# A change to a kernel

A Trainium2 kernel in raw Bass. Each change is traced through the code before it is run; then its result is given, and at the end why.

## The inputs

From the reference program:

~~~python
kernel_name = 'mk_decoder_preln_d1_seqx_r4_7ee32b'
~~~

The reference program's inputs, by name, type and shape:

~~~text
x: float32 [8, 512, 256]
ctx_1024: float32 [8, 512, 256]
L0_attn_Wq: float32 [16, 256, 16]
L0_attn_bq: float32 [16, 16]
L0_attn_Wk: float32 [16, 256, 16]
L0_attn_bk: float32 [16, 16]
L0_attn_Wv: float32 [16, 256, 16]
L0_attn_bv: float32 [16, 16]
L0_attn_Wo: float32 [256, 256]
L0_attn_bo: float32 [256]
L0_xattn_Wq: float32 [256, 256]
L0_xattn_bq: float32 [256]
L0_xattn_Wk: float32 [256, 256]
L0_xattn_bk: float32 [256]
L0_xattn_Wv: float32 [256, 256]
L0_xattn_bv: float32 [256]
L0_ffn_ln1_scale: float32 [256]
L0_ffn_ln1_shift: float32 [256]
L0_ffn_wq: float32 [256, 256]
L0_ffn_wk: float32 [256, 256]
L0_ffn_wv: float32 [256, 256]
L0_ffn_wo: float32 [256, 256]
L0_ffn_bo: float32 [256]
L0_ffn_ln2_scale: float32 [256]
L0_ffn_ln2_shift: float32 [256]
L0_ffn_gate_w: float32 [256, 8]
L0_ffn_w1: float32 [8, 256, 512]
L0_ffn_w2: float32 [8, 256, 512]
L0_ffn_w3: float32 [8, 512, 256]
~~~

## The kernel

This version passes the check below. Parts that the changes do not touch are left out, as marked.

~~~python
import math
from collections import Counter
from contextlib import ExitStack
import concourse.bass as bass
from concourse import mybir
ALU = mybir.AluOpType
ACT = mybir.ActivationFunctionType
AX_X = mybir.AxisListType.X
F32 = mybir.dt.float32
F32R = mybir.dt.float32r
BF16 = mybir.dt.bfloat16
I32 = mybir.dt.int32
U32 = mybir.dt.uint32
P = 128
NSEQ = 8
SEQ = 512
D = 256
KC = D // P
# ... lines 19 to 58 left out
PRO, FIRST, MID, LAST, DRAIN, TAIL = -1, 0, 1, NSEQ - 1, NSEQ, NSEQ + 1
def kind_of(c):
    return {-1: PRO, 0: FIRST, NSEQ - 1: LAST, NSEQ: DRAIN, NSEQ + 1: TAIL}.get(c, MID)
# ... lines 62 to 64 left out
def runs(kind, off):
    at = {PRO: -1, FIRST: 0, MID: 2, LAST: NSEQ - 1, DRAIN: NSEQ, TAIL: NSEQ + 1}[kind] + off
# ... lines 67 to 93 left out
ATT_HOOKS = {
# ... lines 95 to 105 left out
    (2, 1): [("mx1", 0, None), ("q0", 1, 0)],
# ... lines 107 to 162 left out
PARTS = ("q0", "k0", "q1", "k1")
# ... lines 164 to 166 left out
AHEAD_IN = 8 * 16
def attention_phase(nc, mem, rest, consts, x_sb, k_rows, values, name, w, x_dram=None, y_sb=None, out_dram=None, route=None, loads_ahead=()):
    first = x_dram is not None
# ... lines 170 to 174 left out
    with ExitStack() as ctx:
# ... lines 176 to 180 left out
        def sem(n):
            sems.append(nc.alloc_semaphore(name=f"{name}_{n}"))
            return sems[-1]
        def pair(n, shape):
            return [early(f"{n}_{part}", shape, F32R) for part in ("hi", "lo")]
        w_parts = [pair(n, [P, KC, D]) for n in ("wq", "wk", "wv")]
# ... lines 187 to 189 left out
        if not first:
            ln_scale, ln_shift = route["ln1_scale"], route["ln1_shift"]
# ... lines 192 to 197 left out
        hn = early("hn", [P, TT, D])
        assert mem.at == mem.start + HN_OFFSET + TT * D * 4
        ctx_tok = early("ctx_tok", [P, TT, D])
        probs = [early(f"probs{i}", [P, PT_OFF[TT]]) for i in range(2)]
        rest_both = sb("rest32", [P, 2, SEQ])
        rest32 = [rest_both[:, i, :] for i in range(2)]
        maxes = [sb(f"maxes{i}", [P, HG, TT]) for i in range(2)]
        max_parts = sb("max_parts", [P, P], BF16)
        max_rows = sb("max_rows", [2 * HG * TT, P], BF16)
        ctx_raw = sb("ctx_raw", [P, SEQ])
        bv_wide = ctx_raw[:, 0:KC * P].rearrange("p (c n) -> p c n", c=KC)
        sums = sb("sums", [P, TT, HG])
        if first:
            w_loaded = [probs[0][:, n * KC * D:(n + 1) * KC * D].rearrange("p (c n) -> p c n", c=KC) for n in range(3)]
        else:
            w_loaded, ahead_in = route["w_loaded"], route["ahead_in"]
        ctx_t = hn[:].rearrange("p t d -> p (t d)").rearrange("p (c n) -> p c n", c=KC)
        row_ps = [ctx.enter_context(nc.psum_tensor(f"{name}_row{i}", [P, SEQ], F32)) for i in range(ROW_BANKS)]
# ... lines 216 to 222 stand in the diff
        norm_done = ln_steps if first else sem("norm_done")
        part_high, mid_done, low_done = sem("part_high"), sem("mid_done"), sem("low_done")
        parts_out = [[sem(f"parts_out{i}{half}") for half in range(2)] for i in range(2)]
        rows_in = [sem(f"rows_in{g}") for g in range(NG)]
        row_scores, row_max = sem("row_scores"), sem("row_max")
        max_steps, max_out = sem("max_steps"), [sem(f"max_out{i}") for i in range(2)]
        max_in = [sem(f"max_in{g}") for g in range(NG)]
# ... lines 230 to 236 stand in the diff
        w_high, ht_high = sem("w_high"), sem("ht_high")
        bias_copied = None if first else sem("bias_copied")
        fold_steps = sem("fold_steps")
        QK_FOLDED, QK_BIAS, V_FOLDED, BIAS_DONE, FOLD_FULL = (0, 1, 0, 1, 2) if first else (1, 2, 3, 4, 5)
        stream_done, stream_out = (None, None) if first else (sem("stream_done"), sem("stream_out"))
        if not first:
            gate, ln2_scale, ln2_shift, next_row, row_of, one_hot, chosen = (
                route[n] for n in ("gate", "ln2_scale", "ln2_shift", "next_row", "row_of", "one_hot", "chosen"))
            logits, top, top_at, diff, ratio, expert_of, both, pair_w, base, picked, row_f = (
                route[n] for n in ("logits", "top", "top_at", "diff", "ratio", "expert_of", "both", "pair_w", "base", "picked", "row_f"))
            iota_e, iota_i, before_bf, ones_bf, ones, pad_at = (route[n] for n in ("iota_e", "iota_i", "before_bf", "ones_bf", "ones", "pad_at"))
            rstats, rmv, rvar, rroot, rneg = (route[n] for n in ("stats", "mv", "var", "root", "neg"))
            pad_row = ctx_raw[:, 0:ROW]
            made, set_up, route_steps, root_done, rows_normed, ratio_done = (
                sem(n) for n in ("made", "set_up", "route_steps", "root_done", "rows_normed", "ratio_done"))
            scattered = [sem(f"scattered{i}") for i in range(2)]
            pads_made, pads_done, pads_out, table_steps = (
                sem(n) for n in ("pads_made", "pads_done", "pads_out", "table_steps"))
# ... lines 255 to 259 left out
            def reached(b, step):
                return b * len(ROUTE_STEPS) + ROUTE_STEPS.index(step) + 1
# ... lines 262 to 277 left out
                back3 = (c, 0) if g == 3 else (c - 1, g + 1)
                pv = back3 if runs(kind, 0 if g == 3 else -1) else None
                yield g, row, key, pv
        def hooks(c, kind, g, step):
            for job, off, bank in table.get((g, step), []):
                if not first and c + off == 0 and job in AHEAD:
                    continue
                if 0 <= c + off < NSEQ and (job != "stats0" or c == -1):
                    turn = turns.before(c, job) if bank is not None else None
                    yield job, c + off, bank, turn
        def late_hooks(c, kind, g, at, lag, flush=True):
            if lag <= at < NU:
                yield from hooks(c, kind, g, at - lag)
            if at == (NU - 1 if flush else NU):
                for step in range(NU - lag, NU):
                    yield from hooks(c, kind, g, step)
        def tiles(c):
            return bass.ds(c * TT, TT)
# ... lines 296 to 302 stand in the diff
                def load_x(c, parity):
# ... lines 304 to 315 stand in the diff
                def store_parts(c, j, parity):
                    sp.wait_ge(low_done, c * 4 + (j + 1))
                    sp.dma_start(part_dram[parity, j].rearrange("s p t -> p s t"), parts[j][:]).then_inc(parts_out[parity][j // 2], 16)
                def load_rows(c, g, parity):
                    wait_apart(sp, parts_out[parity][g // 2], (c - parity) * 16 + 32, passed["sp"])
                    wait(sp, key_scores, ((c - 1) * NG + (g + 1)) * NU)
                    for rows, order, j0 in ((q_rows, QROWS, 0), (k_rows, KROWS, 1)):
                        src = part_dram[parity, j0 + g // 2 * 2]
                        for r, part in enumerate(order):
                            sp.dma_start(rows[g][r * DK:(r + 1) * DK, :, :],
                                         src[part, (g % 2) * 64:(g % 2) * 64 + 64, :].rearrange("(h d) t -> d h t", h=HG)
                                         ).then_inc(rows_in[g], 16)
                def load_low(e):
                    for i in range(2):
                        wait_apart(sp, scattered[i], (e + 2 - i) // 2 * 2 * TT * 16, passed["sp"])
                    sp.dma_start(route["out_w"][1][:, e].bitcast(F32).rearrange("p c n -> p (c n)"),
                                 out_split_dram[e, :, 1]).then_inc(low_in, 16)
                def body(c, kind, parity):
                    if first and kind in (PRO, FIRST):
                        for b in range(2, 4) if kind == PRO else range(4, NSEQ):
                            wait(sp, x_in[b % 2], b // 2 * 16)
                            load_x(b, b % 2)
                    for g, row, key, pv in slots(c, kind):
                        if (c, g) == (NSEQ, 1):
                            for dst, src, loaded in loads_ahead:
                                sp.dma_start(dst, src).then_inc(loaded, 16)
                        for step in range(NU):
# ... lines 343 to 360 left out
                            for job, b, bank, turn in late_hooks(c, kind, g, step, LAG_STORE, flush=False):
                                if job in PARTS:
                                    store_parts(b, PARTS.index(job), 1 - parity)
# ... lines 364 to 367 left out
                        for job, b, bank, turn in late_hooks(c, kind, g, NU, LAG_STORE, flush=False):
                            if job in PARTS:
                                store_parts(b, PARTS.index(job), 1 - parity)
# ... lines 371 to 380 left out
            def _(pe):
# ... lines 382 to 429 left out
                    if sem_ is not None:
                        mm.then_inc(sem_, 1)
                def fold_shift(which):
                    pe.wait_ge(ahead_in, AHEAD_IN)
                    for n in which:
                        for k in range(KC):
                            for kc in range(KC):
                                mm = pe.matmul(ctx_ps[:, n * KC + k:n * KC + k + 1], w_loaded[n][:, kc, k * P:(k + 1) * P],
                                               ln_shift[:, kc:kc + 1], start=(kc == 0), stop=(kc == KC - 1), skip_group_check=True)
                    mm.then_inc(fold_steps, 1)
                def body(c, kind, parity):
                    if kind == FIRST and first:
                        pe.wait_ge(ones_done, NG)
                    for g, row, key, pvg in slots(c, kind):
                        if kind == PRO and g == 2 and not first:
                            fold_shift((0, 1))
                        if kind == PRO and g == 3 and not first:
                            pe.wait_ge(fold_steps, QK_BIAS)
# ... lines 448 to 455 stand in the diff
                        for step in range(NU):
                            if row:
                                rows_unit(*row, step)
                            if key:
                                key_unit(*key, step)
                            if pvg and step in PV_AT:
                                pv(*pvg, PV_AT[step], parity if g == 3 else 1 - parity)
                            for job, b, bank, turn in hooks(c, kind, g, step):
                                if bank is None:
                                    continue
                                out, full = misc_ps[bank], misc_full[bank]
                                wait(pe, misc_free[bank], turn)
                                k = int(job[2]) if len(job) == 3 else int(job[1])
                                if job[:2] == "rt":
                                    pe.wait_ge(rows_normed, (b + 1) * 2)
                                    transposes(out, [rows_of(b)[:, t, k * P:(k + 1) * P] for t in range(TT)], full)
                                elif job == "gt0":
                                    pe.wait_ge(misc_free[1], turns.before(c, "rt1") + 1)
# ... lines 474 to 478 left out
                                elif job == "cn0":
                                    pe.wait_ge(made, 3)
                                    pe.wait_ge(route_steps, reached(b, "chosen"))
                                    flat = chosen[:].rearrange("p t e -> p (t e)")
                                    pe.matmul(out[:, 0:TT * E_N], before_bf[:], flat, start=True, stop=False, skip_group_check=True)
                                    for t in range(TT):
                                        for at in range(t + 1, TT + 1):
                                            mm = pe.matmul(out[:, at * E_N:(at + 1) * E_N], ones_bf[:], chosen[:, t, :], start=False,
                                                           stop=(t == TT - 1), skip_group_check=True)
                                    mm.then_inc(full, 1)
                                elif job[:2] == "ut":
                                    pe.wait_ge(ctx_out, b * NG + (k + 1))
                                    transposes(out, [ctx_raw[:, t * P:(t + 1) * P] for t in range(TT)], full)
                                elif job[:2] == "mt":
                                    pe.wait_ge(max_steps, (b * NG + (k + 1)) * 2)
                                    pe.transpose(out[:].bitcast(BF16)[:, 0:P], max_parts[:], ident_bf[:]).then_inc(full, 1)
                                elif job[:2] == "ht":
                                    if k == 0:
# ... lines 497 to 509 stand in the diff
                                elif job[:2] == "ct":
                                    transposes(out, [ctx_tok[:, t, k * P:(k + 1) * P] for t in range(TT)], full)
                                elif job[:2] == "wo":
                                    if k == 0:
                                        pe.wait_ge(misc_free[1], turns.before(c, "ct1") + 1)
                                    for t in range(2):
                                        product(out[:, t * D:(t + 1) * D], lambda kc: ctx_t[:, kc, (2 * k + t) * P:(2 * k + t + 1) * P],
                                                lambda kc: wo[:, kc, :], full if t == 1 else None)
                each_body(pe, body, last)
            @block.scalar
            def _(act):
# ... lines 521 to 531 stand in the diff
                            ins = act.activation(w_parts[n][0][:, kc, :], w_loaded[n][:, kc, :], ACT.Copy, scale=ln_scale[:, kc:kc + 1])
                    ins.then_inc(w_high, 1)
                def exp_unit(c, g, u):
                    kt, heads = KEY_UNITS[u]
                    n = SEQ - kt * P
                    if u == 0:
                        wait(act, pv_done, c * NG + (g - 1))
                    act.wait_ge(key_scores, (c * NG + g) * NU + (u + 1))
                    at = PT_OFF[kt] + heads[0] * n
                    act.activation(probs[g % 2][:, at:at + len(heads) * n], key_ps[(u + g) % 2][:, 0:len(heads) * n],
# ... lines 542 to 547 stand in the diff
                            for job, b, bank, turn in late_hooks(c, kind, g, step, LAG_ACT):
                                if job in ("nm0", "nm1"):
                                    act.wait_ge(root_done, (b + 1) * 2)
                                    for t in (0, 1) if job == "nm0" else (2, 3):
                                        row = rows_of(b)[:, t, 0:D]
                                        ins = act.activation(row, row, ACT.Identity, scale=rroot[:, t:t + 1], bias=rneg[:, t:t + 1])
                                    ins.then_inc(rows_normed, 1)
                                elif job == "ratio":
                                    act.wait_ge(route_steps, reached(b, "diff"))
                                    act.activation(ratio[:], diff[:], ACT.Exp).then_inc(ratio_done, 1)
                                if bank is None or job[:2] in ("ut", "wo", "gt", "cn"):
                                    continue
                                k = int(job[2]) if len(job) == 3 else int(job[1])
                                act.wait_ge(misc_full[bank], turn + 1)
                                src, free = misc_ps[bank], misc_free[bank]
                                if job[:2] == "rt":
                                    act.wait_ge(low_done, min(c + 1, NSEQ) * 4)
                                    act.activation(route_ht(k)[:], src[:], ACT.Identity, scale=ln2_scale[:, k:k + 1],
                                                   bias=ln2_shift[:, k:k + 1]).then_inc(free, 1)
# ... lines 567 to 575 left out
                                else:
                                    j = PARTS.index(job)
                                    if kind == PRO and job == "q0":
# ... lines 579 to 610 left out
            def _(dve):
                dve.memset(max_parts[:], 0.0).then_inc(setup_done, 1)
                if first:
# ... lines 614 to 616 left out
                    ins.then_inc(setup_done, 1)
                dve.wait_ge(setup_done, MEMSETS)
# ... lines 619 to 635 left out
                def ln_apply(b, n, src, dst):
                    dve.wait_ge(rstd_done, b * POWS + (n + 1))
                    for t in range(TT):
                        ins = dve.tensor_scalar(dst(t), src(t), mv[:, t, 0:1], rstd[:, t:t + 1], ALU.subtract, ALU.mult)
                    ins.then_inc(norm_done, 1)
                def split(b, bank, turn, j):
                    dve.wait_ge(part_high, b * 4 + (j + 1))
                    wait(dve, low_done, b * 4 + (j - 1))
                    dve.scalar_tensor_tensor(out=rest32[j % 2][:], in0=misc_ps[bank][:], scalar=bias[:, j % 2, j // 2:j // 2 + 1],
                                             in1=parts[j][:, 0, :], op0=ALU.add, op1=ALU.subtract).then_inc(misc_free[bank], 1)
                def max_to_parts(b, g):
# ... lines 647 to 652 left out
                    dve.tensor_tensor(max_parts[:, m:2 * m], mflat, max_parts[:, 0:m], ALU.subtract).then_inc(max_steps, 1)
                def off_two(c, b):
                    return b == c - 2
                def route_job(c, b, job):
# ... lines 657 to 668 left out
                    elif job == "rs2":
# ... lines 670 to 675 left out
                        dve.tensor_scalar(rneg[:], rmv[:, :, 0], -1.0, None, ALU.mult)
# ... lines 677 to 686 left out
                    elif job == "top_at":
# ... lines 688 to 691 left out
                        dve.tensor_tensor(diff[:], top[:, :, 1], top[:, :, 0], ALU.subtract).then_inc(route_steps, 1)
# ... lines 693 to 718 left out
                    elif job == "second":
                        after("first")
                        dve.tensor_tensor(pair_w[:, :, 1], pair_w[:, :, 0], ratio[:], ALU.mult).then_inc(route_steps, 1)
                    elif job == "scaled":
                        after("second")
                        dve.tensor_tensor(picked[:], one_hot[:], pair_w[:].unsqueeze(3).to_broadcast([P, TT, 2, E_N]),
                                          ALU.mult).then_inc(route_steps, 1)
# ... lines 726 to 728 left out
                    elif job == "picked":
                        dve.wait_ge(misc_free[0], turns.before(c, "cn0") + 1)
                        for k in range(2):
                            ins = dve.tensor_tensor(picked[:, :, k, :], one_hot[:, :, k, :], base[:], ALU.mult)
# ... lines 733 to 740 left out
                def make_table():
# ... lines 742 to 759 left out
                    done(dve.scalar_tensor_tensor(out=padded[:], in0=iota_e[:], scalar=-float(REGION), in1=nrow[:], op0=ALU.mult, op1=ALU.add))
                    done(dve.tensor_scalar(padded[:], padded[:], float(P - 1), None, ALU.add))
                    done(dve.tensor_copy(padded_i[:], padded[:]))
                    shift = P.bit_length() - 1
                    done(dve.tensor_scalar(padded_i[:], padded_i[:], shift, None, ALU.logical_shift_right))
                    done(dve.tensor_copy(n_tiles[:], padded_i[:]))
                    done(dve.tensor_tensor_scan(tiles_upto[:], ones[:], n_tiles[:], 0.0, ALU.mult, ALU.add))
                    done(dve.tensor_tensor(passed_tile, iota_t.unsqueeze(2).to_broadcast([1, MT + 1, E_N]),
                                           tiles_upto[0:1, :].unsqueeze(1).to_broadcast([1, MT + 1, E_N]), ALU.is_ge))
                    done(dve.tensor_scalar(padded[:], n_tiles[:], -float(P), float(REGION), ALU.mult, ALU.add))
                    done(dve.tensor_tensor(skipped, passed_tile, padded[0:1, :].unsqueeze(1).to_broadcast([1, MT + 1, E_N]), ALU.mult))
                    done(dve.tensor_reduce(tile_f, skipped, AX_X, ALU.add))
                    done(dve.scalar_tensor_tensor(out=tile_f, in0=iota_t, scalar=float(P), in1=tile_f, op0=ALU.mult, op1=ALU.add))
                    done(dve.tensor_scalar(tile_f, tile_f, float(PAD_TILE), None, ALU.min))
                    done(dve.tensor_copy(tile_row[:], tile_f))
                    done(dve.tensor_reduce(tile_f, passed_tile, AX_X, ALU.add))
                    done(dve.tensor_scalar(tile_f, tile_f, float(E_N - 1), None, ALU.min))
                    done(dve.tensor_copy(tile_expert[:], tile_f))
                if not first:
                    dve.wait_ge(made, 1)
                    dve.tensor_copy(iota_e[:], iota_i[:]).then_inc(set_up, 1)
                    dve.wait_ge(set_up, 1)
# ... lines 782 to 801 stand in the diff
                        if kind == PRO and g == (1 if first else 3):
                            if not first:
                                dve.wait_ge(fold_steps, V_FOLDED)
                                dve.tensor_copy(bias[:, 2, :], ctx_ps[:, 2 * KC:3 * KC]).then_inc(bias_copied, 1)
                                dve.wait_ge(bias_copied, 1)
                            dve.tensor_copy(bv_wide, bias[:, 2, :].unsqueeze(2).to_broadcast([P, KC, P])).then_inc(fold_steps, 1)
                        if kind == PRO and g == 3:
                            dve.wait_ge(fold_steps, FOLD_FULL)
                            dve.wait_ge(consts_in, C_ALL)
                            dve.tensor_tensor(bo_row[:], ctx_ps[:, 0:D], bo_row[:], ALU.add).then_inc(setup_done, 1)
                        for step in range(NU):
                            if row:
                                qt, heads = ROW_UNITS[step]
                                n = (qt + 1) * P
                                dve.wait_ge(row_scores, (c * NG + g) * NU + (step + 1))
                                dve.tensor_reduce(maxes[g % 2][:, heads[0]:heads[-1] + 1, qt],
                                                  row_ps[step % ROW_BANKS][:, 0:len(heads) * n].rearrange("p (h n) -> p h n", n=n),
                                                  AX_X, ALU.max, negate=True).then_inc(row_max, 1)
                            for job, b, bank, turn in late_hooks(c, kind, g, step, LAG_SPLIT):
                                if job in PARTS:
                                    split(b, bank, turn, PARTS.index(job))
                                elif job[:2] == "ht":
                                    k = int(job[2])
                                    dve.wait_ge(ht_high, b * 2 + (k + 1))
                                    dve.tensor_tensor(ht[1][:, k, :], misc_ps[bank][:], ht[0][:, k, :], ALU.subtract).then_inc(misc_free[bank], 1)
                            for job, b, bank, turn in hooks(c, kind, g, step):
# ... lines 828 to 844 left out
                                elif job == "norm1" and kind == PRO:
                                    ln_apply(b, 0, xt, lambda t: hn[:, t, :])
                                elif job[:2] == "ut":
# ... lines 848 to 852 left out
                                    dve.tensor_tensor(
                                        ctx_tok[:, :, k * HG * DK:(k + 1) * HG * DK].rearrange("p t (h n) -> p t h n", h=HG),
                                        src[:, :, :, 0:DK], sums[:].unsqueeze(3).to_broadcast([P, TT, HG, DK]),
                                        ALU.mult).then_inc(misc_free[bank], 1)
# ... lines 857 to 873 left out
            def _(pool):
# ... lines 875 to 887 left out
                def make_places():
                    pool.wait_ge(setup_done, MEMSETS + 3)
                    pool.wait_ge(fold_steps, V_FOLDED)
                    pool.iota(y_sb[:, :, PLACE].bitcast(I32), pattern=[[P, NT]], base=0, channel_multiplier=1).then_inc(made, 1)
                def route_job(c, b, job):
                    if job == "root":
# ... lines 894 to 896 left out
                        pool.tensor_tensor(rneg[:], rneg[:], rroot[:], ALU.mult).then_inc(root_done, 1)
# ... lines 898 to 911 left out
                def body(c, kind, parity):
                    for g, row, key, pvg in slots(c, kind):
                        if kind == PRO and g == 3 and not first:
# ... lines 915 to 917 left out
                        for step in range(NU):
# ... lines 919 to 926 left out
                            for job, b, bank, turn in hooks(c, kind, g, step):
                                if not first and b == c - 2:
                                    route_job(c, b, job)
                                elif job == "norm1":
                                    pool.wait_ge(ln_steps, (b - FROM) * LN_ALL + 3)
                                    pool.tensor_tensor(rstd[:], var_eps[:], minus_half[:].to_broadcast([P, TT]), ALU.pow).then_inc(rstd_done, 1)
                                    if kind != PRO:
                                        pool.tensor_tensor(hn[:], x_sb[:, tiles(b), :], mv[:, :, 0:1].to_broadcast([P, TT, D]),
                                                           ALU.subtract).then_inc(less_mean, 1)
                                elif job == "norm2" and kind != PRO:
                                    pool.wait_ge(rstd_done, (b - FROM) * POWS + 1)
                                    pool.wait_ge(less_mean, b)
                                    dst = hn[:] if first else y_sb[:, tiles(b), 0:D]
                                    pool.tensor_tensor(dst, hn[:], rstd[:].unsqueeze(2).to_broadcast([P, TT, D]), ALU.mult).then_inc(norm_done, 1)
                                elif job == "norm3" and not first:
                                    pool.wait_ge(rstd_done, (b - FROM) * POWS + 1)
                                    pool.tensor_tensor(var2[:], mv[:, :, 1], rstd[:], ALU.mult).then_inc(rstd_done, 1)
                                    pool.wait_ge(rstd_done, (b - FROM) * POWS + 2)
                                    pool.tensor_tensor(var2[:], var2[:], rstd[:], ALU.mult).then_inc(rstd_done, 1)
# ... lines 946 to 951 left out
                                    pool.tensor_tensor(hn[:], y_sb[:, tiles(b), 0:D], rstd2[:].unsqueeze(2).to_broadcast([P, TT, D]),
                                                       ALU.mult).then_inc(ln_steps, 1)
                                elif job == "bias":
                                    pool.wait_ge(setup_done, MEMSETS + 3 + 1)
# ... lines 956 to 959 left out
                            for job, b, bank, turn in late_hooks(c, kind, g, step, LAG_SPLIT):
                                if job in PARTS:
                                    j = PARTS.index(job)
# ... lines 963 to 965 left out
                                    pool.tensor_tensor(parts[j][:, 2, :], rest32[j % 2][:], parts[j][:, 1, :], ALU.subtract).then_inc(low_done, 1)
# ... lines 967 to 972 left out
    passed = {e: ctx.enter_context(nc.semaphore(f"passed_{e}")) for e in ("sp", "dve", "pool", "act")}
# ... lines 974 to 989 left out
CROSS_HOOKS = {
# ... lines 991 to 998 left out
    (3, 0): [("q0", 1, 1)],
# ... lines 1000 to 1010 left out
def cross_phase(nc, mem, rest, consts, x_sb, y_sb, w, ctx_dram, past_sems, w_hidden, w_out, split_dram, out_split_dram, route, w_next):
    ident, minus_half = consts["ident"], consts["minus_half"]
    with ExitStack() as ctx:
# ... lines 1014 to 1018 left out
        def psum(n, count):
            return [ctx.enter_context(nc.psum_tensor(f"cross_{n}{i}", [P, SEQ], F32)) for i in range(count)]
        def sem(n):
            return ctx.enter_context(nc.semaphore(f"cross_{n}"))
# ... lines 1023 to 1025 left out
        route["w_loaded"] = w_rows
        w_turned = [pair(f"{n}_turned", [P, KC, D]) for n in ("wq", "wk", "wv")]
# ... lines 1028 to 1045 left out
        bias_in, w_full, w_high, w_ready = sem("bias_in"), sem("w_full"), sem("w_high"), sem("w_ready")
# ... lines 1047 to 1054 left out
        BIAS_ALL = 3 * 16
        WHOLE, HALVES = 4, 3
# ... lines 1057 to 1087 left out
        with nc.Block() as block:
            @block.sync
            def _(sp):
                for src, dst in ((w["bq"], bq), (w["bk"], bk)):
                    sp.dma_start(dst[:], src.rearrange("(c p) -> p c", p=P),
                                 allow_slow_non_contiguous=True).then_inc(bias_in, 16)
                sp.dma_start(bv_row[:], w["bv"].rearrange("(o n) -> o n", o=1).to_broadcast([P, D])).then_inc(bias_in, 16)
                def load_whole(n):
                    wait(sp, whole_low, n - WHOLE + 1)
                    src = chunk_at(n)[0]
                    dst = whole[n % WHOLE]
                    if len(src.shape) == 3:
                        dst = dst.rearrange("p (c d) -> p c d", c=2)
                    sp.dma_start(dst, src).then_inc(whole_in[n % WHOLE], 16)
                def store_halves(n):
                    sp.wait_ge(whole_low, n + 1)
                    for k, dst in enumerate(chunk_at(n)[1]):
                        sp.dma_start(dst, halves[n % HALVES][k].bitcast(F32)).then_inc(halves_out[n % HALVES], 16)
                def load_ahead():
                    sp.wait_ge(w_full, 3)
                    for src, dst in zip((w_next["wq"], w_next["wk"], w_next["wv"]), w_rows):
                        sp.dma_start(dst, src.rearrange("(c p) n -> p c n", p=P)).then_inc(route["ahead_in"], 16)
                    for n in ("ln1_scale", "ln1_shift", "ln2_scale", "ln2_shift"):
                        sp.dma_start(route[n][:], w_next[n].rearrange("(c p) -> p c", p=P),
                                     allow_slow_non_contiguous=True).then_inc(route["ahead_in"], 16)
                    sp.dma_start(route["gate"][:], w_next["gate_w"].rearrange("(c p) n -> p c n", p=P)).then_inc(route["ahead_in"], 16)
# ... lines 1114 to 1129 left out
            def _(pe):
# ... lines 1131 to 1145 left out
                def body(c, kind, parity):
                    for qt, score, turn_, out_ in slots(c, kind):
                        for step in range(CROSS_STEPS):
                            if step == 0 and score:
                                n = c * TT + qt
                                if qt == 0:
                                    for need in ("q0", "q1", "k0", "k1"):
# ... lines 1153 to 1204 left out
            def _(act):
                for n, src in enumerate((misc_ps[0], misc_ps[1], score_ps[0])):
                    act.wait_ge(w_full, n + 1)
                    act.activation(w_turned[n][0][:].rearrange("p c n -> p (c n)"), src[:], ACT.Copy).then_inc(w_high, 1)
                act.wait_ge(bias_in, BIAS_ALL)
                def body(c, kind, parity):
                    for qt, score, turn_, out_ in slots(c, kind):
                        for step in range(CROSS_STEPS):
# ... lines 1213 to 1221 left out
                            for job, b, bank, turn in hooks(c, kind, qt, step):
# ... lines 1223 to 1232 left out
                                else:
                                    dst, bias = (q_t, bq) if job[0] == "q" else (k_t, bk)
                                    act.activation(dst[1 - parity][0][:, k, :], src[:], ACT.Identity, bias=bias[:, k:k + 1]).then_inc(high, 1)
# ... lines 1236 to 1241 left out
            def _(dve):
                def low(out, src, high):
                    return dve.tensor_tensor(out, src, high, ALU.subtract)
                for n, src in enumerate((misc_ps[0], misc_ps[1], score_ps[0])):
                    dve.wait_ge(w_high, n + 1)
                    hi, lo = (part[:].rearrange("p c n -> p (c n)") for part in w_turned[n])
                    low(lo, src[:], hi).then_inc(w_ready, 1)
                def body(c, kind, parity):
                    for qt, score, turn_, out_ in slots(c, kind):
                        for step in range(CROSS_STEPS):
                            if step == 0 and score:
# ... lines 1253 to 1256 left out
                                dve.tensor_scalar(minus_max[:, qt % 2:qt % 2 + 1], row_max[:, qt % 2:qt % 2 + 1], -1.0, None, ALU.mult).then_inc(minus_done, 1)
# ... lines 1258 to 1262 left out
                            if step == 2 and out_:
# ... lines 1264 to 1271 left out
                                dve.scalar_tensor_tensor(out=xs, in0=out_ps[:, 0:D], scalar=inv_sums[:, oq:oq + 1], in1=xs,
                                                         op0=ALU.mult, op1=ALU.add).then_inc(out_free, 1)
                            for job, b, bank, turn in hooks(c, kind, qt, step):
# ... lines 1275 to 1285 left out
                                elif job == "norm":
                                    dve.wait_ge(rstd_done, b + 1)
                                    for t in range(TT):
                                        ins = dve.tensor_scalar(hn[:, t, :], xt(t), mv[:, t, 0:1], rstd[:, t:t + 1], ALU.subtract, ALU.mult)
                                    ins.then_inc(ln_steps, 1)
                                else:
# ... lines 1292 to 1300 left out
                                    else:
                                        dst, bias = (q_t, bq) if job[0] == "q" else (k_t, bk)
                                        hi, lo = (part[:, k, :] for part in dst[1 - parity])
                                        ins = dve.scalar_tensor_tensor(out=lo, in0=src[:], scalar=bias[:, k:k + 1], in1=hi, op0=ALU.add,
                                                                       op1=ALU.subtract)
                                    ins.then_inc(misc_free[bank], 1)
                        if (c, qt) in NEXT_STATS:
                            next_stats(NEXT_STATS.index((c, qt)))
                        if (c, qt) == NEXT_MEAN:
                            next_mean()
                        if (c, qt) in NEXT_NORM:
                            next_norm(NEXT_NORM.index((c, qt)))
# ... lines 1313 to 1323 left out
                def next_norm(t):
                    if t == 0:
                        dve.wait_ge(ahead_powers, 1)
                    dve.tensor_scalar(y_sb[:, t, 0:D], x_sb[:, t, :], next_mv[:, t, 0:1], next_root[:, t:t + 1],
                                      ALU.subtract, ALU.mult).then_inc(ahead_steps, 1)
                each_body(dve, body)
            @block.gpsimd
            def _(pool):
                nc.clear_and_free_semaphores(past_sems)
                pool.wait_ge(bias_in, BIAS_ALL)
                def body(c, kind, parity):
# ... lines 1335 to 1338 left out
                    for qt in range(TT):
# ... lines 1340 to 1343 left out
                        if runs(kind, 0):
                            for n in chunks_of(c * TT + qt):
                                pool.wait_ge(whole_high, n + 1)
                                pool.tensor_tensor(halves[n % HALVES][1], whole[n % WHOLE], halves[n % HALVES][0], ALU.subtract).then_inc(whole_low, 1)
# ... lines 1348 to 1351 left out
                def next_powers():
# ... lines 1353 to 1355 left out
                    pool.tensor_tensor(var2[:], next_mv[:, :, 1], next_root[:], ALU.mult).then_inc(ahead_powers, 1)
                    pool.wait_ge(ahead_powers, 2)
                    pool.tensor_tensor(var2[:], var2[:], next_root[:], ALU.mult).then_inc(ahead_powers, 1)
# ... lines 1359 to 1362 left out
                def next_rows():
# ... lines 1364 to 1366 left out
                    pool.tensor_tensor(next_hn[:], y_sb[:, 0:TT, 0:D], rstd2[:].unsqueeze(2).to_broadcast([P, TT, D]), ALU.mult)
                each_body(pool, body)
def make_route(nc, ctx, mem):
# ... lines 1370 to 1373 left out
    return dict(
# ... lines 1375 to 1387 left out
        ahead_in=ctx.enter_context(nc.semaphore("ahead_in")), cross_w_in=ctx.enter_context(nc.semaphore("cross_w_in")),
        cross_ctx_in=[ctx.enter_context(nc.semaphore(f"cross_ctx_in{i}")) for i in range(2)])
def expert_phase(nc, mem, consts, y_sb, route, sorted_dram, out_rows):
    ident = consts["ident"]
    hidden_w = route["hidden"]
    tile_expert, tile_row, ln_scale, ln_shift = (route[n] for n in ("tile_expert", "tile_row", "ln2_scale", "ln2_shift"))
    mem = mem.again()
    with ExitStack() as ctx:
        def sb(n, shape, dt=F32):
            return [mem.take(f"expert_{n}{i}", shape, dt) for i in range(2)]
        def psum(n, count):
            return [ctx.enter_context(nc.psum_tensor(f"expert_{n}{i}", [P, HID], F32)) for i in range(count)]
        def sem(n):
            return ctx.enter_context(nc.semaphore(f"expert_{n}"))
# ... lines 1402 to 1431 left out
        with nc.Block() as block:
# ... lines 1433 to 1502 left out
            def _(act):
                def step(j, k, m):
# ... lines 1505 to 1508 left out
                    if turn is not None:
                        act.wait_ge(turned, turn + 1)
                        for kc in range(KC):
                            ins = act.activation(turned_rows[:, kc, :], turn_ps[0][:, kc * P:(kc + 1) * P], ACT.Identity,
                                                 scale=ln_scale[:, kc:kc + 1], bias=ln_shift[:, kc:kc + 1])
# ... lines 1514 to 1521 left out
            def _(dve):
                def step(j, k, m):
                    turn, hid, out = parts(j)
                    if out is not None:
                        dve.wait_ge(ht_high, out + 1)
                        dve.tensor_tensor(hidden_t[1][:].rearrange("p c n -> p (c n)"), ht_ps[0][:],
                                          hidden_t[0][:].rearrange("p c n -> p (c n)"), ALU.subtract).then_inc(ht_done, 1)
                    if turn is not None:
                        dve.wait_ge(rows_high, turn + 1)
                        dve.tensor_tensor(rows_t[1][k][:], turned_rows, rows_t[0][k][:], ALU.subtract).then_inc(rows_low, 1)
                    if hid is not None:
# ... lines 1533 to 1535 left out
                        dve.tensor_tensor(hidden[:], b_ps[h][:], hidden[:], ALU.mult).then_inc(hidden_done, 1)
                    if out is not None:
# ... lines 1538 to 1541 left out
                        dve.tensor_scalar(result[k][:], out_ps[k][:, 0:D], meta[m][:, bass.ds(e + 1, 1)], None, ALU.mult).then_inc(result_done, 1)
                each_tile(dve, -2, step)
def decoder_layer(nc, a, out_dram):
    with ExitStack() as ctx:
# ... lines 1546 to 1558 left out
        split_dram = nc.dram_tensor("split_weights", (E_N, P, 2, 2, KC, HID), F32).ap()
        out_split_dram = nc.dram_tensor("split_out_weights", (E_N, P, 2, HC * D), F32).ap()
# ... lines 1561 to 1566 left out
        loads_ahead = [(dst, a["L0_xattn_" + n].rearrange("(c p) n -> p c n", p=P), route["cross_w_in"])
                       for n, dst in zip(("Wq", "Wk", "Wv"), cross_w_rows)]
        loads_ahead += [(dst, a["ctx_1024"][i].rearrange("(t p) d -> p t d", p=P), route["cross_ctx_in"][i])
                        for i, dst in enumerate(cross_ctx_rows)]
        past_sems = attention_phase(nc, early, rest, consts, x_sb, k_rows, values, "self", {n: a["L0_attn_" + m] for n, m in dict(
            wq="Wq", wk="Wk", wv="Wv", wo="Wo", bq="bq", bk="bk", bv="bv", bo="bo").items()}, x_dram=a["x"], loads_ahead=loads_ahead)
        cross_phase(nc, early, rest, consts, x_sb, y_sb, {n: a["L0_xattn_" + m] for n, m in dict(
            wq="Wq", wk="Wk", wv="Wv", bq="bq", bk="bk", bv="bv").items()}, a["ctx_1024"], past_sems, (a["L0_ffn_w1"], a["L0_ffn_w2"]), a["L0_ffn_w3"], split_dram, out_split_dram, route,
            {n: a["L0_ffn_" + n] for n in ("wq", "wk", "wv", "ln1_scale", "ln1_shift", "ln2_scale", "ln2_shift", "gate_w")})
# ... lines 1576 to 1578 left out
_INS = ["x", "ctx_1024"] + ["L0_attn_" + n for n in ("Wq", "bq", "Wk", "bk", "Wv", "bv", "Wo", "bo")] + [
    "L0_xattn_" + n for n in ("Wq", "bq", "Wk", "bk", "Wv", "bv")] + [
    "L0_ffn_" + n for n in ("ln1_scale", "ln1_shift", "wq", "wk", "wv", "wo", "bo", "ln2_scale", "ln2_shift", "gate_w", "w1", "w2", "w3")]
# ... lines 1582 to 1596 left out
~~~

## The check

Each version is built for the chip and then run in the instruction-level simulator with its race detector on. The run must end, and the outputs must be finite and agree with the reference within bounds. A version can fail by a data race, a semaphore race, a deadlock, NaN or inf, wrong values, a read of memory that it has not written, or a refusal by the build. The simulator fills memory that was never written with NaN and refuses most reads of bytes that still belong to an earlier tile. The race detector takes semaphore waits and drains, with what follows from them, as order. Queue order serves between TensorE's matmuls and transposes, except in the row-tile case below; on another engine it does not order a compute instruction's write after an earlier compute instruction's read, whatever the distance. It also counts as data races, when nothing orders them, two engines on one PSUM bank and 32-partition quadrant, reads included; two matmuls from different row tiles of one tiling mode into one bank and quadrant; and two Pool instructions in which different Q7 cores both read or both write the same 16 partitions, the cores being counted from each operand's start partition. A wait on an engine's compute instruction covers its earlier compute instructions. Most reads of SBUF or PSUM bytes last written under another tensor's name are refused, padding included.

## Change 1, to the kernel above

~~~diff
--- before.py
+++ after.py
@@ -216,7 +216,7 @@
         key_ps = [ctx.enter_context(nc.psum_tensor(f"{name}_key{i}", [P, SEQ], F32)) for i in range(2)]
         ctx_ps = ctx.enter_context(nc.psum_tensor(f"{name}_ctx", [P, SEQ], F32))
         misc_ps = [ctx.enter_context(nc.psum_tensor(f"{name}_misc{i}", [P, SEQ], F32)) for i in range(2)]
-        weights_in, consts_in = sem("weights_in"), sem("consts_in")
+        weights_in, bias_in, consts_in = [sem(f"{n}_in") for n in ("wq", "wk", "wv")] if first else None, sem("bias_in"), sem("consts_in")
         x_in = [sem(f"x_in{i}") for i in range(2)] if first else None
         setup_done, ones_done = sem("setup_done"), sem("ones_done")
         ln_steps, rstd_done, resid_done, less_mean = sem("ln_steps"), sem("rstd_done"), sem("resid_done"), sem("less_mean")
@@ -230,7 +230,7 @@
         key_scores, exp_done, mask_done = sem("key_scores"), sem("exp_done"), sem("mask_done")
         pv_done, ctx_out, sums_done = sem("pv_done"), sem("ctx_out"), sem("sums_done")
         LN_ALL, POWS, FROM = (4, 1, 0) if first else (4, 5, 1)
-        W_ALL, C_ALL = (16 * 6, 16 * 5) if first else (0, 16 * 2)
+        W_ALL, BIAS_ALL, C_ALL = 16 * KC, 16 * 3, 16 * 2
         MEMSETS = 2 if first else 1
         passed = consts["passed"]
         misc_full, misc_free = [sem(f"misc_full{i}") for i in range(2)], [sem(f"misc_free{i}") for i in range(2)]
@@ -296,7 +296,7 @@
         def load_head_weights(eng, n):
             for kc in range(KC):
                 eng.dma_start(w_loaded[n][:, kc, :].rearrange("p (h k) -> p h k", h=H),
-                              w[("wq", "wk", "wv")[n]][:, kc * P:(kc + 1) * P, :].rearrange("h p k -> p h k")).then_inc(weights_in, 16)
+                              w[("wq", "wk", "wv")[n]][:, kc * P:(kc + 1) * P, :].rearrange("h p k -> p h k")).then_inc(weights_in[n], 16)
         with nc.Block() as block:
             @block.sync
             def _(sp):
@@ -304,12 +304,12 @@
                     sp.dma_start(x_sb[:, tiles(c), :],
                                  x_dram[bass.ds(c, 1), :, :].rearrange("o (t p) d -> p (o t) d", p=P)).then_inc(x_in[parity], 16)
                 def load_column(dst, src):
-                    sp.dma_start(dst, src, allow_slow_non_contiguous=True).then_inc(consts_in, 16)
+                    sp.dma_start(dst, src, allow_slow_non_contiguous=True).then_inc(bias_in, 16)
                 if first:
                     load_x(0, 0)
-                    load_head_weights(sp, 2)
                     for n, src in enumerate((w["bq"], w["bk"], w["bv"])):
                         load_column(bias[:, n, :], src.rearrange("(c g) k -> (g k) c", c=KC))
+                    load_head_weights(sp, 2)
                     load_x(1, 1)
                 sp.dma_start(wo[:], w["wo"].rearrange("(c p) n -> p c n", p=P)).then_inc(consts_in, 16)
                 sp.dma_start(bo_row[:], w["bo"].rearrange("(o n) -> o n", o=1).to_broadcast([P, D])).then_inc(consts_in, 16)
@@ -448,8 +448,7 @@
                             fold_shift((2,))
                         if kind == PRO and g == 3:
                             pe.wait_ge(fold_steps, BIAS_DONE)
-                            if not first:
-                                pe.wait_ge(consts_in, C_ALL)
+                            pe.wait_ge(consts_in, C_ALL)
                             product(ctx_ps[:, 0:D], lambda kc: bv_wide[:, kc, :], lambda kc: wo[:, kc, :], fold_steps)
                         if kind == FIRST and g == 3:
                             pe.wait_ge(setup_done, MEMSETS + 3 + 1)
@@ -497,13 +496,15 @@
                                         wait(pe, ln_steps, (b + 1 - FROM) * LN_ALL)
                                     transposes(out, [hn[:, t, k * P:(k + 1) * P] for t in range(TT)], full)
                                 elif job[0] in "qk":
-                                    if kind == PRO and job == "q0":
-                                        pe.wait_ge(setup_done, MEMSETS + 3)
+                                    if kind == PRO and k == 0:
+                                        pe.wait_ge(setup_done, MEMSETS + (1 if job == "q0" else 2))
                                     if job == "q0":
                                         pe.wait_ge(misc_free[1], turns.before(c, "ht1") + 1)
                                     wt = w_parts["qk".index(job[0])]
                                     split_product(out[:], lambda kc, i: wt[i][:, kc, k * P:(k + 1) * P], lambda kc, i: ht[i][:, kc, :], full)
                                 elif job[0] == "v":
+                                    if kind == PRO and k == 0:
+                                        pe.wait_ge(setup_done, MEMSETS + 3)
                                     for t in range(2):
                                         split_product(out[:, t * D:(t + 1) * D], lambda kc, i: ht[i][:, kc, (2 * k + t) * P:(2 * k + t + 1) * P],
                                                       lambda kc, i: w_parts[2][i][:, kc, :], full if t == 1 else None)
@@ -521,11 +522,11 @@
                 if first:
                     load_head_weights(act, 0)
                     load_head_weights(act, 1)
-                    act.wait_ge(weights_in, W_ALL)
                 else:
                     act.wait_ge(ahead_in, AHEAD_IN)
-                for n in range(3):
+                def high_weights(n):
                     if first:
+                        act.wait_ge(weights_in[n], W_ALL)
                         ins = act.activation(w_parts[n][0][:], w_loaded[n], ACT.Copy)
                     else:
                         for kc in range(KC):
@@ -542,6 +543,8 @@
                                    ACT.Exp, scale=DK ** -0.5).then_inc(exp_done, 1)
                 def body(c, kind, parity):
                     for g, row, key, pvg in slots(c, kind):
+                        if kind == PRO and g >= 1:
+                            high_weights(g - 1)
                         for step in range(NU):
                             if key:
                                 exp_unit(*key, step)
@@ -782,20 +785,20 @@
                     dve.tensor_scalar(next_row[0][:], iota_e[:], float(REGION), None, ALU.mult).then_inc(set_up, 1)
                 def body(c, kind, parity):
                     for g, row, key, pvg in slots(c, kind):
-                        if kind == PRO and g == 1:
+                        if kind == PRO and g >= 1:
+                            n = g - 1
+                            if not first and n == 0:
+                                dve.wait_ge(ahead_in, AHEAD_IN)
+                            dve.wait_ge(w_high, n + 1)
                             if first:
-                                dve.wait_ge(consts_in, C_ALL)
+                                ins = dve.tensor_tensor(w_parts[n][1][:], w_loaded[n], w_parts[n][0][:], ALU.subtract)
                             else:
-                                dve.wait_ge(ahead_in, AHEAD_IN)
-                            for n in range(3):
-                                dve.wait_ge(w_high, n + 1)
-                                if first:
-                                    ins = dve.tensor_tensor(w_parts[n][1][:], w_loaded[n], w_parts[n][0][:], ALU.subtract)
-                                else:
-                                    for kc in range(KC):
-                                        ins = dve.scalar_tensor_tensor(out=w_parts[n][1][:, kc, :], in0=w_loaded[n][:, kc, :], scalar=ln_scale[:, kc:kc + 1],
-                                                                       in1=w_parts[n][0][:, kc, :], op0=ALU.mult, op1=ALU.subtract)
-                                ins.then_inc(setup_done, 1)
+                                for kc in range(KC):
+                                    ins = dve.scalar_tensor_tensor(out=w_parts[n][1][:, kc, :], in0=w_loaded[n][:, kc, :], scalar=ln_scale[:, kc:kc + 1],
+                                                                   in1=w_parts[n][0][:, kc, :], op0=ALU.mult, op1=ALU.subtract)
+                            ins.then_inc(setup_done, 1)
+                            if first and n == 0:
+                                dve.wait_ge(bias_in, BIAS_ALL)
                         if kind == PRO and g == 2 and not first:
                             dve.wait_ge(fold_steps, QK_FOLDED)
                             dve.tensor_copy(bias[:, 0:2, :].rearrange("p n k -> p (n k)"), ctx_ps[:, 0:2 * KC]).then_inc(fold_steps, 1)
~~~

### Trace

1. Hunks in order.
 - `weights_in` becomes a list of three semaphores if `first`, else None; `bias_in` is new.
 - The constants become `W_ALL`=32, `BIAS_ALL`=48, `C_ALL`=32.
 - `load_head_weights` increments `weights_in[n]`.
 - SP: `load_column` increments `bias_in`; the bias columns are issued before weight 2.
 - PE at PRO g 3 waits on `consts_in` in both phases.
 - PE waits on `setup_done` at q0, k0 and v0 become MEMSETS+1, +2, +3.
 - ACT: the loop over n becomes `high_weights(n)`, called at PRO g=n+1.
 - DVE: the low parts move to PRO g=1, 2, 3, one n each; the bias wait follows n=0.

2. Build. The conditional expression binds tighter than the commas, so three names receive three values. The old `weights_in` of the second phase disappears and `bias_in` takes its place; the first phase gains three semaphores. The Trainium skill's overview gives 256 semaphores per core; the full total cannot be formed from the printed lines. No operand changes shape or engine, so no new legality question arises. In the DVE body `n = g - 1` is reassigned later by `n = (qt + 1) * P`, after its last use.

3. Counts. Each weight has KC=2 DMAs of 16, giving 32 = `W_ALL` on its own semaphore. There are three columns, 48 = `BIAS_ALL`. `wo` and `bo_row` give 32 = `C_ALL`. The old 16*5 was 3+2, so nothing printed is missing. Every wait is for a full total, so a partial DMA count cannot meet it.

4. Is `bias` read before its DMA lands? In the first phase DVE at g=1 does low part 0, then `dve.wait_ge(bias_in, BIAS_ALL)`, then the `bv_wide` copy, which raises `fold_steps` to 1. DVE splits come later on that queue. ACT reads bias for its q0 high part; the line after `if kind == PRO and job == "q0":` is left out. The constant QK_BIAS is 1 in the first phase, exactly the value that copy makes, and ACT q0 must already wait for the folded bias in the second phase. A wait for it would cover `bias_in`. This stays unseen, but the constants fit.

5. Is `wo` read early? The old first phase had it covered through DVE's `consts_in` wait before `fold_steps`. That wait is gone, and PE now has its own `pe.wait_ge(consts_in, C_ALL)` directly before `product`. The read of `bo_row` on DVE keeps its own `consts_in` wait. Later `wo` readers sit behind PE's g 3 wait in program order. That closes it.

6. Weight parts, first trip. n=0: ACT g=1 waits `weights_in[0]`, writes hi, `w_high`=1; DVE g=1 waits `w_high` 1, writes lo, `setup_done`=M+1 (M=2). q0 stands at hook (2,1) with offset 1, so PE meets it at PRO g=2 with b=0 and waits M+1. Both hi and lo are covered, since DVE waited on ACT. q1 reads the same weights and follows q0 on PE. k0 waits M+2, which follows `w_high` 2. v0 waits M+3, which follows `w_high` 3.

7. `setup_done` increments: the printed ones are all DVE's (memsets, three lows, `bo_row`), the memsets being waited for by DVE itself. M+1, M+2 and M+3 each name one DVE instruction in queue order. `bo_row` follows low 2 on the same queue, so it cannot stand in for it.

8. Deadlock for k0? PE at k0 needs M+2, made at the start of DVE g=2. That needs `w_high` 2, made at the start of ACT g=2. DVE and ACT reach the start of g=2 after flushing only g=0 and g=1 hooks, because `late_hooks` flushes within its slot. k0 follows q0, which is at (2,1), so no earlier slot's flush can wait for it. No cycle.

9. Deadlock for v0? M+3 is made at DVE g=3, after ACT g=3 calls `high_weights(2)`. If v0 were hooked in PRO g=2, ACT's flush of g=2 would wait for `misc_full` of v0 while PE waits for ACT's g=3: a cycle. The hook's place is left out. q0 at (2,1) follows ht1 (`turns.before(c, "ht1")`), and v needs `ht` too; k0, q1, k1, mt and ut jobs also share the slots, so g=3 or later is more likely for v0. The printed lines do not prove this.

10. If v0 for b=0 were instead in the FIRST body, the new wait would never execute. PE would then depend on an indirect chain: DVE's g=3 `bo_row` step follows low 2, and row scores need parts stored after DVE splits. Placement is again unseen, and an order is likely but not shown.

11. Second phase at g=2: PE `fold_shift((0,1))` waits only `ahead_in` and makes `fold_steps` 1; DVE does low 1, then waits 1 and copies to 2. PE passes q0 (M+1) and k0 (M+2), reaches g=3, waits 2, folds to 3. DVE at g=3 does low 2, waits 3, copies bias, `fold_steps` 4; PE waits BIAS_DONE 4 and product makes 5. DVE waits 5. No cycle.

12. Pool `make_places` waits M+3 and `V_FOLDED`. Its call site is left out, though the PRO g 3 branch fits it. DVE's splits at g=2 need `low_done` of g=2 jobs only, which Pool flushes in g=2, so DVE can reach low 2 while Pool waits at g=3.

13. Aliasing. In the first phase `w_loaded` is `probs[0]`, now read by ACT and DVE until PRO g=3. Its next writer is ACT's first `exp_unit` with even g. ACT's own queue does not order that write after its read. DVE's low 2 waited `w_high` 3, covering ACT's read. `exp_unit` waits `key_scores` from PE; PE at PRO g=3 does v0 with M+3 if it is there. Independently, PE's ctx product uses `bv_wide` from DVE and covers less, but key scores subtract row maxima that DVE makes after PRO, and a wait on that DVE instruction covers low 2. Three buffers take 1536 words of probs[0]; their extent did not change.

14. In the second phase `w_loaded` was already read by PE at PRO g=3 in `fold_shift((2,))`, so its bytes had to live until then. ACT and DVE reads now end in the same slot, and DVE's reads precede its later row-max increments.

15. Moved SP issue order: weight 2 goes after the biases, with its own semaphore. DMAs wait on nothing, so `high_weights(2)` always ends. ACT's loads for 0 and 1 are issued before the body.

16. Weighing. No printed line gives a failure. The riskiest new access is v0's read of `w_parts[2]`, closed by `pe.wait_ge(setup_done, MEMSETS + 3)` if v0 is in PRO g=3; a g=2 placement would deadlock. The new reuse distance on `probs[0]` is closed through `w_high` and the row maxima. The forecast is that the version passes, with the hidden hook table as the remaining doubt.

Verdict before the run: it passes the check (chance of passing: 80 in 100).

### Result

The version passed the check. It also gave the right result on a Trainium2 chip.

## Why change 1 passed

A near version failed with a data race:

~~~text
RaceCondition: Single-core race (core 0)
READ(self_wk_hi_136) without proper synchronization with prior op WRITE(self_wk_hi_136) which is Activation instruction #8, but this READ is only synchronized with Activation instructions through #7.
Prior Instruction I-4683 : ACT Activation wait:S[self_wk_in]>=32 out=[dt.float32r@self_wk_hi_136_set:[[512, 128], [1, 512]]] in=[dt.float32@self_probs0_159_set+512:[[5120, 128], [1, 512]], 0, 1, 0] func=ActivationFunctionType.Copy  update:S[self_w_high]++1
[cut]
~~~

From that version to this one:

~~~diff
--- before.py
+++ after.py
@@ -497,6 +497,6 @@
                                     transposes(out, [hn[:, t, k * P:(k + 1) * P] for t in range(TT)], full)
                                 elif job[0] in "qk":
-                                    if kind == PRO and job == "q0":
-                                        pe.wait_ge(setup_done, MEMSETS + "qkv".index(job[0]) + 1)
+                                    if kind == PRO and k == 0:
+                                        pe.wait_ge(setup_done, MEMSETS + (1 if job == "q0" else 2))
                                     if job == "q0":
                                         pe.wait_ge(misc_free[1], turns.before(c, "ht1") + 1)
@@ -504,4 +504,6 @@
                                     split_product(out[:], lambda kc, i: wt[i][:, kc, k * P:(k + 1) * P], lambda kc, i: ht[i][:, kc, :], full)
                                 elif job[0] == "v":
+                                    if kind == PRO and k == 0:
+                                        pe.wait_ge(setup_done, MEMSETS + 3)
                                     for t in range(2):
                                         split_product(out[:, t * D:(t + 1) * D], lambda kc, i: ht[i][:, kc, (2 * k + t) * P:(2 * k + t + 1) * P],
~~~

The change replaces one wait for all three weights by one wait per weight, so each PE reader needs its own threshold. The riskiest place is the first k product in PRO. `high_weights(1)` writes `w_parts[1][0]` on ACT and raises `w_high` to 2; DVE waits `w_high` for `n + 1` = 2, writes the low part and raises `setup_done` to MEMSETS+2. PE's k0 wait for that value covers both halves, since the DVE instruction itself waited on ACT. v0 does the same with MEMSETS+3.

The near version kept `job == "q0"` in the condition, so its index expression could only give MEMSETS+1 and no k or v job waited. Its message shows a read of `self_wk_hi_136` ordered only through Activation #7, while the write of wk's high part, waiting `self_wk_in`, is #8. That reader is likely PE's k0. The differing lines are `if kind == PRO and k == 0:` and the `setup_done` wait under it in the q/k branch, and the added v wait; the message bears on the condition in the q/k branch, and the v read without its wait was not run on its own.

The deciding rule, from the code and the message: a wait covers only what precedes the counted increment.

The trace in hindsight. The forecast was right. Step 6 decided it: thresholds MEMSETS+1, +2 and +3 each follow `w_high` 1, 2 and 3. 

Steps 4, 9, 10 and 12 rested on left-out lines: ACT's q0 bias wait, v0's hook and Pool's call site. Step 13 leaned on row maxima for the `probs[0]` reuse, with the score-side waits unprinted. The pass settles that no deadlock from v0's placement and no reported race on `probs[0]` occurs; it does not print where v0 sits.

To carry over. When one wait for several loaded weights is split into a count per weight, check that the first reader of each weight waits for its own count, and that the condition around the wait can be true for that reader.
